# A change to a kernel

A Trainium2 kernel in raw Bass. Each change is traced through the code before it is run; then its result is given, and at the end why.

## The inputs

From the reference program:

~~~python
kernel_name = 'mk_xattn_ffn_d4_seqx_r8_3784f4'
~~~

The reference program's inputs, by name, type and shape:

~~~text
x: float32 [8, 256, 128]
ctx_1024: float32 [8, 512, 128]
fside_BxS2_0: float32 [8, 512]
mask_Bx1xSxS2_ik0: int32 [8, 1, 256, 512]
mask_BxS2_bf1: bool [8, 512]
L0_ffn_router_w: float32 [16, 128]
L0_ffn_router_b: float32 [16]
L0_ffn_w1: float32 [512, 128]
L0_ffn_b1: float32 [512]
L0_ffn_w2: float32 [128, 512]
L0_ffn_b2: float32 [128]
L1_xattn_Wv: float32 [128, 128]
L1_xattn_Wk: float32 [128, 128]
L1_xattn_Wq: float32 [128, 128]
L1_xattn_Wo: float32 [128, 128]
L1_xattn_bo: float32 [128]
L1_ffn_norm1_w: float32 [128]
L1_ffn_w1: float32 [512, 128]
L1_ffn_act_scale: float32 [1]
L1_ffn_act_bias: float32 [1]
L1_ffn_norm2_w: float32 [512]
L1_ffn_w2: float32 [128, 512]
L2_xattn_Wq: float32 [1024, 128]
L2_xattn_Wkv: float32 [2048, 128]
L2_xattn_Wout: float32 [128, 1024]
L2_xattn_b_out: float32 [128]
L2_ffn_wqkv: float32 [2, 128, 1536]
L2_ffn_q_scale: float32 [2, 64]
L2_ffn_k_scale: float32 [2, 64]
L2_ffn_wo: float32 [2, 512, 128]
L2_ffn_ln_g: float32 [2, 128]
L2_ffn_ln_b: float32 [2, 128]
L2_ffn_w1: float32 [2, 128, 682]
L2_ffn_b1: float32 [2, 682]
L2_ffn_w2: float32 [2, 341, 128]
L2_ffn_b2: float32 [2, 128]
L3_xattn_wq: float32 [128, 128]
L3_xattn_bq: float32 [128]
L3_xattn_wk: float32 [128, 128]
L3_xattn_bk: float32 [128]
L3_xattn_wv: float32 [128, 128]
L3_xattn_bv: float32 [128]
L3_xattn_wo: float32 [128, 128]
L3_xattn_bo: float32 [128]
L3_ffn_clip_x: float32 [1]
L3_ffn_clip_down: float32 [1]
L3_ffn_w_gate: float32 [352, 128]
L3_ffn_w_up: float32 [352, 128]
L3_ffn_w_down: float32 [128, 352]
~~~

## The kernel

This version passes the check below. Parts that the changes do not touch are left out, as marked.

~~~python
import numpy as np
import concourse.bass as bass
from concourse import mybir
from contextlib import ExitStack
F32 = mybir.dt.float32
BF16 = mybir.dt.bfloat16
I32 = mybir.dt.int32
U8 = mybir.dt.uint8
ACT = mybir.ActivationFunctionType
ALU = mybir.AluOpType
AX = mybir.AxisListType
P = 128
B = 8
D = 128
S = 256
KV = 512
TPB = S // P
CPB = KV // P
NT = B * TPB
PAIRS = B // 2
AHEAD = 2
HEADS = 16
# ... lines 23 to 26 left out
        self.sem = ctx.enter_context(nc.semaphore(name))
        self.before = 0
    def after(self, n):
        return self.sem, n + self.before
class Ring:
# ... lines 32 to 47 left out
    def empty(self, i, u, m):
        s, n = self.at(i, u, m)
        return self.drained[s].after(n + 1)
# ... lines 51 to 59 left out
class Machine:
    def __init__(self, nc, ctx, dram):
# ... lines 62 to 76 left out
        self.parts_split = sig("parts_split")
# ... lines 78 to 93 left out
        self.passed = sig("passed")
# ... lines 95 to 116 left out
        self.zeroed = sig("zeroed")
        self.h_moved = sig("h_moved")
        self.step = sig("step")
        self.act_step = sig("act_step")
        self.pool_step = sig("pool_step")
# ... lines 122 to 132 left out
def load_constants(m, ctx):
# ... lines 134 to 138 left out
    at = 0
# ... lines 140 to 144 left out
    with nc.Block() as block:
# ... lines 146 to 156 left out
        def _(pool):
            for s in m.signals:
                if s is not m.loaded:
                    pool.sem_inc(s.sem, 2)
    for s in m.signals:
        s.before += 32 if s is m.loaded else 2
class Norm:
    def __init__(self, m, ctx, tiles, tag, buffers=2, dummies=0):
        self.m, self.tiles = m, tiles
        self.st = sbuf(m, ctx, f"st_{tag}", [P, tiles, 6])
        self.mv = sbuf(m, ctx, f"mv_{tag}", [P, tiles, 2])
        self.ve = sbuf(m, ctx, f"ve_{tag}", [P, tiles])
# ... lines 169 to 178 stand in the diff
            dve.sem_inc(m.passed.sem, 1)
            for j in js:
# ... lines 181 to 187 stand in the diff
                                  ALU.subtract, ALU.mult).then_inc(m.normed.sem, 1)
    def pool(self, pool, b):
        m, half = self.m, self.tiles // 2
        for w in range(2):
            pool.wait_ge(*m.var_eps.after(2 * b + w + 1))
            pool.tensor_tensor(self.rs[:, w * half:w * half + half], self.ve[:, w * half:w * half + half],
                               m.consts["minus_half"][:, 0:half], ALU.pow).then_inc(m.row_rstd.sem, 1)
    def close(self, steps):
        m, t = self.m, self.tiles
        for s, n in ((m.row_stats, t), (m.row_moments, t), (m.var_eps, 2), (m.row_rstd, 2), (m.normed, t)):
            s.before += n * steps
def l0_cross_attention(m):
    nc, d, x, k = m.nc, m.dram, m.x, m.consts
    with ExitStack() as ctx:
        sb = lambda name, shape, dt=F32: sbuf(m, ctx, f"{name}_l0x", shape, dt)
        norm = Norm(m, ctx, NT, "l0x", buffers=1)
        ctxT = sb("ctxT", [P, (B + 1) * KV])
        rows = sb("rows", [P, (B + 1) * CPB, D])
        xnT = sb("xnT", [P, (B + 2) * S])
        xs = [sb(f"xs{u}", [P, S]) for u in range(2)]
        nmax, sums, inv = sb("nmax", [P, 2, TPB]), sb("sums", [P, 2, TPB]), sb("inv", [P, 2, TPB])
        probs = [sb(f"probs{j}", [P, KV]) for j in range(TPB)]
        pT = [sb(f"pT{j}", [P, CPB, P]) for j in range(TPB)]
        TURNS = NT // 4
        ring = Ring([psum(m, ctx, f"ring{n}_l0x", [P, 512]) for n in range(2)], m.filled, m.drained, 0, lead=TURNS)
        first = lambda f: (0, 0, f - ring.lead)
        s_ps = [psum(m, ctx, f"s_ps{j}_l0x", [P, KV]) for j in range(TPB)]
        t_ps = [psum(m, ctx, f"t_ps{j}_l0x", [P, KV]) for j in range(TPB)]
        y_ps = [psum(m, ctx, f"y_ps{u}_l0x", [P, TPB * D]) for u in range(2)]
        with nc.Block() as block:
            @block.sync
            def _(sp):
                for b in range(B + 1):
                    if b >= 2:
                        sp.wait_ge(*m.streamed[b % 2].after(32 * (b // 2)))
                    sp.dma_start(ctxT[:, b * KV:(b + 1) * KV], d["ctxT"][:, b * KV:(b + 1) * KV]).then_inc(m.streamed[b % 2].sem, 16)
                    sp.dma_start(rows[:, b * CPB:(b + 1) * CPB, :], d["ctx"][b * KV:(b + 1) * KV, :].rearrange("(c p) d -> p c d", p=P))\
# ... lines 225 to 228 left out
            def _(pool):
                pool.memset(xnT[:, B * S:], 0.0).then_inc(m.zeroed.sem, 1)
                norm.pool(pool, 0)
            @block.vector
            def _(dve):
                norm.vector(dve, 0, 0, lambda j: x[:, j, :])
# ... lines 235 to 239 left out
                with dve.Fori(0, PAIRS) as i:
                    for u in range(2):
# ... lines 242 to 250 left out
                        for j in range(TPB):
                            ins = dve.scalar_tensor_tensor(out=x[:, TPB * b + j, :], in0=y_ps[u][:, j * D:(j + 1) * D],
                                                           scalar=inv[:, u, j:j + 1], in1=x[:, TPB * b + j, :],
                                                           op0=ALU.mult, op1=ALU.add)
# ... lines 255 to 257 left out
            def _(act):
                turn_all(m, None, act, ring, first, None, xnT)
# ... lines 260 to 263 left out
                act.wait_ge(*m.zeroed.after(1))
                for f in range(TURNS):
                    act.wait_ge(*ring.empty(*first(f)))
                for b in range(2):
                    act.activation(xs[b][:], xnT[:, b * S:(b + 1) * S], ACT.Copy).then_inc(m.h_moved.sem, 1)
                for j in range(TPB):
                    exponential(0, 0, j)
                with act.Fori(0, PAIRS) as i:
                    for u in range(2):
                        b = 2 * i + u
                        act.activation(xs[u][:], xnT[:, bass.ds((b + 2) * S, S)], ACT.Copy).then_inc(m.h_moved.sem, 1)
# ... lines 275 to 312 left out
def turn_all(m, pe, act, ring, first, src, dst, at0=0):
    for f in range(NT // 4):
        at = first(at0 + f)
# ... lines 316 to 324 left out
def l0_block_ffn(m):
# ... lines 326 to 328 left out
    T, BT = B * S, 512
    STEPS, TS = T // BT, BT // P
    with ExitStack() as ctx:
        sb = lambda name, shape, dt=F32: sbuf(m, ctx, f"{name}_l0f", shape, dt)
        norm = Norm(m, ctx, NT, "l0f", buffers=1)
# ... lines 334 to 336 left out
        xnT = sb("xnT", [P, T])
# ... lines 338 to 343 left out
        TURNS = NT // 4
# ... lines 345 to 347 left out
        ring = Ring([psum(m, ctx, f"ring{n}_l0f", [P, BT]) for n in range(4)], m.filled, m.drained, HC // 2, lead=TURNS + 1)
        first = lambda f: (0, 0, f - ring.lead)
# ... lines 350 to 352 left out
        with nc.Block() as block:
            @block.sync
            def _(sp):
                for dst, src in ((router[:], d["L0_ffn_router_w"]), (router_b[:], d["L0_ffn_router_b"]), (w1[:], d["L0_ffn_w1"]),
                                 (b2[:], d["L0_ffn_b2"].rearrange("o (p n) -> (o p) n", n=1)),
                                 (w2[:], d["L0_ffn_w2"].rearrange("(c p) d -> p c d", p=P))):
                    sp.dma_start(dst, src).then_inc(m.loaded.sem, 16)
# ... lines 360 to 364 left out
            def _(pool):
                pool.memset(chosenT[:], 0.0).then_inc(m.zeroed.sem, 1)
                norm.pool(pool, 0)
            @block.vector
            def _(dve):
# ... lines 370 to 376 left out
                dve.wait_ge(*ring.empty(*at))
                dve.sem_inc(m.passed.sem, 1)
# ... lines 379 to 383 left out
                dve.sem_inc(m.passed.sem, 1)
# ... lines 385 to 388 left out
                for c in range(HC):
                    dve.wait_ge(*ring.empty(STEPS - 1, 0, HID + c))
                with dve.Fori(0, STEPS) as i:
                    for c in range(HC):
                        cols = hT[:, c, bass.ds(i * BT, BT)]
                        dve.wait_ge(*ring.full(i, 0, SPREAD + c))
                        dve.tensor_tensor(cols, ring.bank(0, SPREAD + c)[:], cols, ALU.mult).then_inc(ring.drains(0, SPREAD + c), 1)
                with dve.Fori(0, STEPS // 2) as i:
                    for u in range(2):
                        dve.wait_ge(*m.turned.after(2 * i + u + 1))
                        tiles = x[:, bass.ds(TS * (2 * i + u), TS), :]
# ... lines 400 to 403 left out
            def _(act):
# ... lines 405 to 411 left out
                act.wait_ge(*m.zeroed.after(1))
# ... lines 413 to 421 left out
            def _(pe):
# ... lines 423 to 426 left out
                for f in range(TURNS):
                    pe.wait_ge(*ring.empty(*first(f)))
                for j in range(NT):
                    out = ring.bank(*at[1:])[:, j * NB:(j + 1) * NB]
                    pe.matmul(out, k["ones"][0:1, :], router_b[:], start=True, stop=False)
                    ins = pe.matmul(out, xnT[:, j * P:(j + 1) * P], router[:], start=False, stop=True)
                ins.then_inc(ring.fills(*at[1:]), 1)
                with pe.Fori(0, STEPS) as i:
                    for c in range(HC):
                        pe.wait_ge(*ring.free(i, 0, HID + c))
                        pe.matmul(ring.bank(0, HID + c)[:], w1[:, c * P:(c + 1) * P], xnT[:, bass.ds(i * BT, BT)], start=True, stop=True)\
# ... lines 438 to 446 left out
                for w in range(2):
                    pe.wait_ge(*ring.empty(0, 0, CHOICE + w))
# ... lines 449 to 453 left out
                with pe.Fori(0, STEPS // 2) as i:
                    for u in range(2):
                        for c in range(HC):
                            pe.wait_ge(*ring.empty(2 * i + u, 0, SPREAD + c))
# ... lines 458 to 467 left out
        norm.close(1)
        ring.close(2 + STEPS * HC)
        for s, n in ((m.loaded, 16 * (5 + HC)), (m.step, 2 * NT + 2), (m.zeroed, 1), (m.mask_ready, 1), (m.pv_done, STEPS), (m.pv_copied, STEPS),
                     (m.turned, STEPS), (m.x_updated, STEPS)):
            s.before += n
def head_attention(m, tag, hd, wq, wk, wv, wo, bo, bq=None, bk=None, bv=None, mask=None, key_mask=None, key_bias=None):
    nc, d, x, k = m.nc, m.dram, m.x, m.consts
    small = hd == D // HEADS
    G = 4 if small else 2
    NG = HEADS // G
    W = P // G
    NK = 1 if small else NG
    VW = HEADS * W
# ... lines 481 to 486 left out
    TURNS = B * S // 512
# ... lines 488 to 490 left out
    Q = OUT + 1
    K = Q + (0 if small else HEADS * S // 512)
    V = K + (1 if small else 0)
    GROUP = V + VF
    PER = GROUP + NG
    after = {SUMS: 2, OUT: 14 if small else 9}
    after.update({SPREAD + n: 3 + DEEP + n for n in range(OUT - SPREAD)})
    after.update({K: 0} if small else {Q + n: 10 + n for n in range(V - Q)})
# ... lines 499 to 502 left out
    assert max(after[f] for f in range(Q, V)) < UNITS - DEEP and max(after[f] for f in range(GROUP)) < UNITS - 1
    with ExitStack() as ctx:
        norm = Norm(m, ctx, NT, tag, buffers=1)
# ... lines 506 to 508 left out
        wo_s = sb("wo", [P, NG, D])
        bo_s = sb("bo", [1, D])
        ctxT = [sb(f"ctxT{u}", [P, KV]) for u in range(2)]
        xnT = sb("xnT", [P, (B + 1) * S])
        q = [sb(f"q{u}", [P, HEADS, S], BF16 if small else F32) for u in range(2)]
        v = [sb(f"v{u}", [P, CPB, VW]) for u in range(2)]
        nmax = sb("nmax", [P, 2, UNITS])
        sums = sb("sums", [P, 2, TPB, HEADS])
        inv = sb("inv", [P, TPB * HEADS])
        inv_rest, nothing = sb("inv_rest", [P, TPB * HEADS]), sb("nothing", [P, TPB * HEADS])
        inv_parts = sb("inv_parts", [P, TPB, 3, HEADS], BF16)
        invT = sb("invT", [P, S], BF16)
# ... lines 521 to 527 stand in the diff
            q_all = sb("q_all", [P, (B + 1) * S])
            k_all = sb("k_all", [P, KV])
# ... lines 530 to 548 stand in the diff
            key_u8 = sb("key_u8", [P, (B + 1) * KV], U8)
            zeros += [key_u8[:, B * KV:]]
        if masked:
            mask_b = [sb(f"mask_b{u}", [P, TPB if mask is not None else 1, KV], BF16) for u in range(2)]
            minus_s = [sb(f"minus_s{n}", [P, KV]) for n in range(DEEP)]
        KBW = B * KV // P
# ... lines 555 to 569 stand in the diff
        s_ps = [psum(m, ctx, f"s_ps{n}_{tag}", [P, KV]) for n in range(DEEP)]
        t_ps = [psum(m, ctx, f"t_ps{n}_{tag}", [P, KV]) for n in range(2)]
        if not small:
            folds = s_ps + t_ps
            QUART = HEADS // 4
            folded_heads = lambda n: wqk[:, n // 2 * 2 * QUART + n % 2:n // 2 * 2 * QUART + 2 * QUART:2, :]
        turn = lambda i, u, f: (i, u, order.index(f))
        prepared = lambda f: first(0) if small and f == K else (0, 0, f - GROUP)
        last_turn = lambda i, u: (i - 1 + u, 1 - u)
        def bank_before(b_i, u, c):
            g = c // (G * TPB) - 2
            return turn(b_i, u, GROUP + g) if g >= 0 else turn(*last_turn(b_i, u), GROUP + NG + g)
        first = lambda f: (0, 0, f - ring.lead)
# ... lines 583 to 587 left out
        cols512 = lambda f: slice(512 * f, 512 * f + 512)
        with nc.Block() as block:
            @block.sync
            def _(sp):
                def stream(b, u):
                    sp.dma_start(ctxT[u][:], d["ctxT"][:, bass.ds(b * KV, KV)]).then_inc(m.streamed[u].sem, 16)
# ... lines 594 to 596 left out
                for dst, src in ((wk_s[:], wk), (wq_s[:], wq)):
                    sp.dma_start(dst, src.rearrange("(g p) n -> p g n", p=P)).then_inc(m.qk_loaded.sem, 16)
                for u in range(2):
                    stream(u, u)
                loads = [(wv_s[:], wv), (bo_s[:], bo)]
                if key_bias is not None:
                    loads.append((kb[:], key_bias.rearrange("o (p n) -> (o p) n", p=P)))
                if not small:
                    loads.append((wo_s[:], wo.rearrange("(g p) n -> p g n", p=P)))
                if bq is not None:
                    loads += [(bq_s[:], bq.rearrange("o (p n) -> (o p) n", n=1)),
                              (bk_s[:], bk.rearrange("o (p n) -> (o p) n", n=1))]
                if key_mask is not None:
                    loads.append((key_u8[:, 0:B * KV], key_mask[0].partition_broadcast(P)))
                for dst, src in loads:
# ... lines 612 to 618 stand in the diff
                    n += G
                if bv is not None:
                    for h in range(G):
                        sp.dma_start(bv_s[W * h:W * h + hd, :], bv[hd * h:hd * (h + 1), :])\
                            .then_inc(m.loaded.sem, 16)
                    n += G
                assert n == NLOAD
                if key_bias is not None:
                    sp.wait_ge(*m.parts_ready.after(1))
                    for r in range(3):
                        sp.dma_start(bias_rows[r:r + 1, 0:B * KV], kb_part[:, r, :]).then_inc(m.rows_moved.sem, 16)
                    sp.wait_ge(*m.rows_moved.after(48))
                def stack(i, u):
                    b = 2 * i + u + 1
                    sp.wait_ge(*m.parts_split.after(2 * b + 1))
                    for w in range(2):
# ... lines 635 to 640 stand in the diff
                            sp.dma_start(q[1 - u][64 * w + row:64 * w + row + hd, w:HEADS:2, :],
                                         parts[64 * w:64 * w + 64, of_q, KV:KV + S]).then_inc(m.stacked[1 - u].sem, 16)
                        if key_bias is not None:
                            sp.dma_start(kT[1 - u][64 * w + BIAS:64 * w + BIAS + 3, :, :],
# ... lines 645 to 650 stand in the diff
                    for u in range(2):
                        if small:
                            sp.wait_ge(*ring.full(*turn(i, u, GROUP)))
                        else:
                            sp.wait_ge(*m.scores_ready.after(UNITS * (2 * i + u + 1)))
                        stream(2 * i + u + AHEAD, u)
                        if small:
                            stack(i, u)
                for u in range(2):
                    sp.wait_ge(*m.streamed[u].after(per_load * (PAIRS + 1)))
                    if small:
# ... lines 662 to 695 stand in the diff
                    pool.wait_ge(*m.sums_inverted.after(b + 1))
                    pool.tensor_tensor(part(0), heads(inv), heads(nothing), ALU.add).then_inc(m.inv_step.sem, 1)
                    pool.wait_ge(*m.inv_step.after(3 * b + 1))
                    pool.tensor_tensor(heads(inv_rest), heads(inv), part(0), ALU.subtract).then_inc(m.inv_step.sem, 1)
                    pool.wait_ge(*m.inv_step.after(3 * b + 2))
                    pool.tensor_tensor(part(1), heads(inv_rest), heads(nothing), ALU.add).then_inc(m.inv_step.sem, 1)
# ... lines 702 to 708 stand in the diff
                    pool.wait_ge(*m.zeroed.after(NFIRST + len(later_zeros) + n))
                    pool.sem_inc(m.passed.sem, 1)
                    pool.memset(t, 1.0).then_inc(m.zeroed.sem, 1)
                pool.wait_ge(*m.zeroed.after(NFIRST + NLATER))
                pool.sem_inc(m.passed.sem, 1)
                pool.wait_ge(*m.ready_made.after(1))
                pool.sem_inc(m.passed.sem, 1)
                with pool.Fori(0, PAIRS) as i:
# ... lines 717 to 730 stand in the diff
                    dve.wait_ge(*m.turned.after(1))
                    dve.tensor_copy(bo_s[:], t_ps[0][0:1, 0:D]).then_inc(m.step.sem, 1)
                    done += 1
                if bq is not None:
                    dve.tensor_scalar(bq_s[:], bq_s[:], hd ** -0.5, None, ALU.mult).then_inc(m.step.sem, 1)
                    done += 1
                if key_bias is not None:
                    for r in range(2):
                        dve.tensor_copy(kb_part[:, r, :], kb[:]).then_inc(m.step.sem, 1)
                        dve.wait_ge(*m.step.after(done + 1))
                        dve.tensor_tensor(kb[:], kb[:], kb_part[:, r, :], ALU.subtract).then_inc(m.step.sem, 1)
                        dve.wait_ge(*m.step.after(done + 2))
                        done += 2
                    dve.tensor_copy(kb_part[:, 2, :], kb[:]).then_inc(m.step.sem, 1)
                    done += 1
                dve.wait_ge(*m.step.after(done))
# ... lines 747 to 752 stand in the diff
                        if f == SPREAD:
                            dve.wait_ge(*ring.empty(*turn(*last_turn(i, u), PER - 1)))
                        dve.wait_ge(*ring.full(*at))
                        g = 2 * (f - SPREAD)
                        og = o[1 - u][:, g:g + 2, :].rearrange("p g t -> p (g t)")
                        dve.tensor_tensor(og, ring.bank(*at[1:])[:], og, ALU.mult).then_inc(ring.drains(*at[1:]), 1)
                    if f == OUT:
                        dve.wait_ge(*ring.full(*at))
                        rows = m.x_padded[:, bass.ds(TPB * (2 * i + u), TPB), :]
                        dve.tensor_tensor(rows, ring.bank(*at[1:])[:, 0:TPB * D].rearrange("p (t d) -> p t d", d=D), rows, ALU.add)\
                            .then_inc(ring.drains(*at[1:]), 1)
                    if V <= f < GROUP:
# ... lines 765 to 768 left out
                        else:
                            c, half = divmod(f - V, VW // 512)
                            dve.tensor_copy(v[1 - u][:, c, cols512(half)], ring.bank(*at[1:])[:]).then_inc(ring.drains(*at[1:]), 1)
                def convert_mask(i, u):
# ... lines 773 to 776 left out
                    else:
                        of = key_u8[:, bass.ds(b * KV, KV)].unsqueeze(1)
# ... lines 779 to 785 left out
                for f in range(V, GROUP):
                    drain(-1, 1, f, prepared(f))
                with dve.Fori(0, PAIRS) as i:
                    for u in range(2):
                        b = 2 * i + u
                        invert_sums(b, u)
                        for n in range(UNITS + DEEP):
# ... lines 793 to 798 left out
                            if n < UNITS:
                                dve.wait_ge(*m.scores_ready.after(UNITS * b + n + 1))
                                if masked:
                                    if n == 0:
                                        dve.wait_ge(*m.mask_ready.after(b + 1))
                                    dve.sem_inc(m.passed.sem, 1)
                                    dve.tensor_tensor_reduce(out=minus_s[n % DEEP][:], in0=s_ps[n % DEEP][:],
                                                             in1=mask_b[u][:, n % TPB if mask is not None else 0, :], scale=-1.0,
                                                             scalar=3e38, op0=ALU.add, op1=ALU.min,
# ... lines 808 to 811 left out
                            if DEEP <= n:
                                for f in due[n - DEEP]:
                                    drain(i, u, f, turn(i, u, f))
# ... lines 815 to 820 left out
            def _(act):
                def drain(i, u, f, at):
# ... lines 823 to 825 left out
                    if f == SUMS:
                        act.wait_ge(*ring.full(*at))
                        act.activation(invT[0:3 * HEADS, :], ring.bank(*at[1:])[0:3 * HEADS, 0:S], ACT.Copy).then_inc(ring.drains(*at[1:]), 1)
                    if Q <= f < K:
# ... lines 830 to 833 left out
                    if K <= f < V:
                        act.wait_ge(*ring.full(*at))
                        to = k_all[:]
# ... lines 837 to 840 left out
                if small:
                    act.wait_ge(*m.loaded.after(16 * NLOAD))
                    drain(-1, 1, K, prepared(K))
# ... lines 844 to 848 left out
                for f in range(TURNS):
                    at = first(T0 + f)
                    act.wait_ge(*ring.full(*at))
                    act.activation(xnT[:, cols512(f)], ring.bank(*at[1:])[:], ACT.Copy).then_inc(ring.drains(*at[1:]), 1)
                if small:
                    act.wait_ge(*m.ready_made.after(1))
                    for f in range(TURNS):
# ... lines 856 to 860 left out
                        else:
                            act.activation(q_all[:, cols512(f)], ring.bank(*at[1:])[:], ACT.Identity, bias=bq_s[:, 0:1],
                                           scale=hd ** -0.5).then_inc(ring.drains(*at[1:]), 1)
                for f in range(V if small else Q, GROUP):
                    drain(-1, 1, f, prepared(f))
                with act.Fori(0, PAIRS) as i:
                    for u in range(2):
                        b = 2 * i + u
                        for n in range(UNITS + DEEP):
# ... lines 870 to 881 left out
                            if DEEP <= n:
                                for f in due[n - DEEP]:
                                    drain(i, u, f, turn(i, u, f))
                        for f in due[UNITS]:
                            drain(i, u, f, turn(i, u, f))
# ... lines 887 to 889 left out
            def _(pe):
# ... lines 891 to 896 left out
                def fill(i, u, f, at):
# ... lines 898 to 905 left out
                    elif f < OUT:
                        if f == SPREAD:
                            pe.wait_ge(*ring.empty(at[0], at[1], at[2] + (order.index(SUMS) - order.index(SPREAD) if i is not PAIRS else -1)))
# ... lines 909 to 913 left out
                    elif f == OUT:
                        pe.wait_ge(*ring.free(*at))
                        pe.wait_ge(*ring.empty(at[0], at[1], at[2] + (order.index(OUT - 1) - order.index(OUT) if i is not PAIRS else -1)))
# ... lines 917 to 939 left out
                    else:
# ... lines 941 to 946 left out
                        else:
                            c, half = divmod(f - V, VW // 512)
# ... lines 949 to 975 left out
                for f in range(TURNS if small else 0):
                    at = first(T0 + TURNS + f)
                    pe.wait_ge(*ring.empty(*first(T0 + f)))
# ... lines 979 to 984 left out
                for f in range(max(0, TURNS - RING), TURNS):
                    pe.wait_ge(*ring.empty(*first(T0 + f)))
                for f in range(V if small else Q, GROUP):
                    fill(-1, 1, f, prepared(f))
                for f in range(max(V, GROUP - RING), GROUP):
                    pe.wait_ge(*ring.empty(*prepared(f)))
                for n in range(DEEP):
                    scores(0, 0, n)
                with pe.Fori(0, PAIRS) as i:
                    for u in range(2):
                        b = 2 * i + u
                        for n in range(UNITS):
# ... lines 997 to 1004 left out
                            else:
                                if n + DEEP == UNITS:
                                    for f in range(max(Q, V - RING), V):
                                        pe.wait_ge(*ring.empty(*turn(i, u, f)))
# ... lines 1009 to 1011 left out
                        for f in range(max(V, GROUP - 4), GROUP):
                            pe.wait_ge(*ring.empty(*turn(i, u, f)))
# ... lines 1014 to 1037 left out
def l3_cross_attention(m):
    d = m.dram
    head_attention(m, "l3x", 8, d["L3_xattn_wq"], d["L3_xattn_wk"], d["L3_xattn_wv"], d["L3_xattn_wo"], d["L3_xattn_bo"],
                   bq=d["L3_xattn_bq"], bk=d["L3_xattn_bk"], bv=d["L3_xattn_bv"], key_bias=d["time_bias"])
def l1_bit_ffn(m):
# ... lines 1043 to 1046 left out
    TS = NT // STEPS
    EPS_NORM, EPS_Q, QMAX = 1e-8, 1e-5, 127.0
    with ExitStack() as ctx:
        sb = lambda name, shape, dt=F32: sbuf(m, ctx, f"{name}_l1f", shape, dt)
        norm = Norm(m, ctx, NT, "l1f", buffers=1)
# ... lines 1052 to 1057 left out
        small = lambda name: [sb(f"{name}{s}", [P, NT]) for s in range(2)]
# ... lines 1059 to 1075 left out
        with nc.Block() as block:
            @block.sync
            def _(sp):
                for dst, src in ((w[:, 0, :], d["L1_ffn_w1"]),
# ... lines 1080 to 1084 left out
                    sp.dma_start(dst, src).then_inc(m.loaded.sem, 16)
                sp.wait_ge(*m.loaded.after(96))
            @block.gpsimd
            def _(pool):
# ... lines 1089 to 1091 left out
                with pool.Fori(0, STEPS) as i:
                    rows = bass.ds(TS * i, TS)
                    pool.wait_ge(*m.squares_ready.after(i + 2))
                    pool.sem_inc(m.passed.sem, 1)
                    pool.tensor_tensor(rr[1][:, rows], ms[1][:, rows], k["minus_half"][:, 0:TS], ALU.pow).then_inc(m.powers_ready.sem, 1)
            @block.vector
            def _(dve):
                norm.vector(dve, 0, 0, lambda j: x[:, j, :])
                dve.wait_ge(*m.loaded.after(96))
                dve.tensor_reduce(wsum[:], w[:], AX.X, ALU.add, apply_absolute_value=True).then_inc(m.ready_made.sem, 1)
# ... lines 1102 to 1106 left out
                for n in range(2):
                    dve.tensor_scalar(w[:, n, :], w[:, n, :], wscale[:, n:n + 1], MAGIC, ALU.mult, ALU.add).then_inc(m.step.sem, 1)
                dve.wait_ge(*m.step.after(4))
                dve.tensor_scalar(w[:], w[:], MAGIC, 1.0, ALU.subtract, ALU.min).then_inc(m.step.sem, 1)
# ... lines 1111 to 1135 left out
                def round_rows(s, at, tiles, tile, r, dst, rows):
                    for j in range(tiles):
                        row = r[:, tile(j), :]
                        dve.tensor_scalar(row, row, qs[s][:, tile(j)], MAGIC, ALU.mult, ALU.add).then_inc(m.step.sem, 1)
                    dve.wait_ge(*m.step.after(at + tiles))
                    dve.tensor_scalar(dst[:, rows, :], r[:, rows, :], MAGIC, QMAX, ALU.subtract, ALU.min).then_inc(m.x_quantised.sem, 1)
# ... lines 1142 to 1160 left out
            def _(act):
# ... lines 1162 to 1169 left out
                def square_hidden(i):
                    act.wait_ge(*m.scales_ready.after(1))
                    for j in range(TS):
                        act.wait_ge(*m.scores_ready.after(TS * i + j + 1))
                        act.sem_inc(m.passed.sem, 1)
                        act.activation(h[:, bass.ds(TS * i + j, 1), :].rearrange("p t n -> p (t n)"), h_ps[j][:], ACT.Relu,
                                       scale=cc[0][:, bass.ds(TS * i + j, 1)]).then_inc(m.act_step.sem, 1)
                    rows = h[:, bass.ds(TS * i, TS), :]
                    act.wait_ge(*m.act_step.after(TS * (i + 1)))
                    act.sem_inc(m.passed.sem, 1)
                    act.activation(rows, rows, ACT.Square).then_inc(m.h_squared.sem, 1)
                    act.wait_ge(*m.h_squared.after(i + 1))
                    act.sem_inc(m.passed.sem, 1)
                    act.activation(rows, rows, ACT.Identity, scale=gain[:, 0:1], bias=offset[:, 0:1]).then_inc(m.squared_affine.sem, 1)
                    act.wait_ge(*m.squared_affine.after(i + 1))
                    act.sem_inc(m.passed.sem, 1)
# ... lines 1186 to 1239 left out
def shift_tokens(m, pe, dve, act, ring, first, hb):
    x, k = m.x, m.consts
    half, tiles = D // 2, NT // 2
    if dve is not None:
        dve.tensor_copy(hb[:, :, 0:half], x[:, :, 0:half]).then_inc(m.unshifted.sem, 1)
    for w in range(2):
        at = first(w)
# ... lines 1247 to 1255 left out
def local_attention(m, layer):
    nc, d, x, k = m.nc, m.dram, m.x, m.consts
    NH, HD = 8, 64
    INNER = NH * HD
    NG = NH // 2
# ... lines 1261 to 1264 left out
    TURN = QK + 2 * TPB
    V = TURN + 2 * TPB
# ... lines 1267 to 1269 left out
    GROUP = OUT + 1
    PER = GROUP + NG
    after = {QK: 0, QK + 1: 0, QK + 2: 1, QK + 3: 2, SUMS: 2, TURN: 2, TURN + 1: 3, TURN + 2: 3, TURN + 3: 4, SPREAD: 5,
             SPREAD + 1: 5, V: 6, V + 1: 6, OUT: 7}
# ... lines 1274 to 1276 left out
    SHIFTS, TURNS = 2, NT // 4
    AHEAD_OF_LOOP = [(0, f) for f in range(SUMS)] + [(1, f) for f in range(QK, TURN)]
    CHAIN = 3 * TPB
    with ExitStack() as ctx:
# ... lines 1281 to 1294 left out
        kT = [sb(f"kT{u}", [P, NG, S]) for u in range(2)]
# ... lines 1296 to 1298 left out
        inv, inv_rest, nothing = [sb(n, [P, TPB * NH]) for n in ("inv", "inv_rest", "nothing")]
        inv_parts = sb("inv_parts", [P, TPB, 3, HEADS], BF16)
        invT = sb("invT", [P, S], BF16)
# ... lines 1302 to 1305 left out
        ring = Ring([psum(m, ctx, f"ring{n}_l2a{layer}", [P, 512]) for n in range(RING)], m.filled, m.drained, PER,
                    lead=SHIFTS + TURNS + len(AHEAD_OF_LOOP))
        s_ps = [psum(m, ctx, f"s_ps{n}_l2a{layer}", [P, 512]) for n in range(DEEP)]
        t_ps = [psum(m, ctx, f"t_ps{n}_l2a{layer}", [P, 512]) for n in range(2)]
        first = lambda f: (0, 0, f - ring.lead)
        prepared = lambda b, f: first(SHIFTS + TURNS + AHEAD_OF_LOOP.index((b, f)))
        turn = lambda i, u, f: (i, u, order.index(f))
# ... lines 1313 to 1315 left out
        with nc.Block() as block:
# ... lines 1317 to 1325 left out
            def _(pool):
                zeros = [hT[:, B * S:], o[1][:], nothing[:], inv_parts[:], invT[:]] + [t[:] for t in q]
# ... lines 1328 to 1367 left out
            def _(dve):
# ... lines 1369 to 1439 left out
                with dve.Fori(0, PAIRS) as i:
                    for u in range(2):
                        b = 2 * i + u
                        at = lambda f: turn(i, u, f)
                        for n in range(NH + DEEP):
# ... lines 1445 to 1451 left out
                            if n < NH:
                                dve.wait_ge(*m.scores_ready.after(NH * b + n + 1))
                                dve.sem_inc(m.passed.sem, 1)
                                for j, cols in enumerate(TILES):
                                    dve.tensor_tensor_reduce(out=minus_s[n % DEEP][:, cols], in0=s_ps[n % DEEP][:, cols], in1=k["band"][:, cols],
                                                             scale=-1.0, scalar=3e38, op0=ALU.add, op1=ALU.min,
# ... lines 1458 to 1477 left out
            def _(act):
# ... lines 1479 to 1483 left out
                def drain(i, u, f, at):
# ... lines 1485 to 1489 left out
                    if TURN <= f < V and (f - TURN) % 2 == 0:
                        cols = slice((f - TURN) // 2 * P, ((f - TURN) // 2 + 1) * P)
# ... lines 1492 to 1649 left out
def gelu_ffn(m, layer):
# ... lines 1651 to 1654 left out
    T, BT = B * S, 512
    NB, TB = T // BT, BT // P
    with ExitStack() as ctx:
        sb = lambda name, shape, dt=F32: sbuf(m, ctx, f"{name}_l2f{layer}", shape, dt)
        norm = Norm(m, ctx, NT, f"l2f{layer}", buffers=1)
# ... lines 1660 to 1670 left out
        SHIFTS, TURNS = 2, NT // 4
        ring = Ring([psum(m, ctx, f"ring{n}_l2f{layer}", [P, BT]) for n in range(2 * NC)], m.filled, m.drained, NC,
                    lead=SHIFTS + TURNS)
        y_ps = [psum(m, ctx, f"y_ps{u}_l2f{layer}", [P, BT]) for u in range(2)]
        yT_ps = ring.banks[0:2]
        first = lambda f: (0, 0, f - ring.lead)
        assert PAIRS == NB
        with nc.Block() as block:
# ... lines 1679 to 1696 left out
            def _(dve):
# ... lines 1698 to 1710 left out
                with dve.Fori(0, NB // 2) as i:
                    for u in range(2):
                        n = 2 * i + u
                        dve.wait_ge(*m.turned.after(n + 1))
                        tiles = x[:, bass.ds(TB * n, TB), :]
# ... lines 1716 to 1719 left out
            def _(act):
                shift_tokens(m, None, None, act, ring, first, hb)
                act.wait_ge(*m.loaded.after(16 * NLOAD))
                for f in range(TURNS):
                    at = first(SHIFTS + f)
                    act.wait_ge(*ring.full(*at))
                    act.activation(hT[:, f * BT:(f + 1) * BT], ring.bank(*at[1:])[:], ACT.Identity, bias=lb[:, 0:1],
                                   scale=lg[:, 0:1]).then_inc(ring.drains(*at[1:]), 1)
# ... lines 1728 to 1774 left out
def l2_local_transformer(m):
    nc, x = m.nc, m.x
    with ExitStack() as ctx:
        norm = Norm(m, ctx, NT, "l2t", buffers=1, dummies=TPB)
# ... lines 1779 to 1802 left out
def l3_quantised_ffn(m):
    nc, d, x, k = m.nc, m.dram, m.x, m.consts
    I = 352
# ... lines 1806 to 1808 left out
    T = B * S
    BT = 512
    NB, TB = T // BT, BT // P
    with ExitStack() as ctx:
        sb = lambda name, shape, dt=F32: sbuf(m, ctx, f"{name}_l3f", shape, dt)
        norm = Norm(m, ctx, NT, "l3f", buffers=1)
# ... lines 1815 to 1822 left out
        top, peak, scale = sb("top", [P, 2]), sb("peak", [1, 2]), sb("scale", [P, 2])
# ... lines 1824 to 1832 left out
        with nc.Block() as block:
# ... lines 1834 to 1848 left out
            def _(dve):
# ... lines 1850 to 1916 left out
                with dve.Fori(0, NB // 2) as i:
                    for u in range(2):
# ... lines 1919 to 1923 left out
                        tiles = x[:, bass.ds(TB * n, TB), :]
# ... lines 1925 to 1954 left out
            def _(pe):
# ... lines 1956 to 1980 left out
                with pe.Fori(0, NB) as n:
                    for c, r in enumerate(ROWS):
                        if c == 0:
                            pe.wait_ge(*m.hidden_ready.after(NC * n))
                        cols = bass.ds(n * BT, BT)
# ... lines 1986 to 2026 left out
def shape_constants():
# ... lines 2028 to 2044 left out
    half = np.arange(0, 64, 2, dtype=f)
# ... lines 2046 to 2051 left out
    scale = (base[None, :] ** power[:, None]).astype(f)
    scale = np.concatenate([scale, scale], -1)
# ... lines 2054 to 2106 left out
~~~

## The check

Each version is built for the chip and then run in the instruction-level simulator with its race detector on. The run must end, and the outputs must be finite and agree with the reference within bounds. A version can fail by a data race, a semaphore race, a deadlock, NaN or inf, wrong values, a read of memory that it has not written, or a refusal by the build. The simulator fills memory that was never written with NaN and refuses most reads of bytes that still belong to an earlier tile.

## Change 1, to the kernel above

~~~diff
--- before.py
+++ after.py
@@ -169,10 +169,13 @@
         self.rs = sbuf(m, ctx, f"rs_{tag}", [P, tiles])
         self.padded = [sbuf(m, ctx, f"xn{u}_{tag}", [P, dummies + tiles, D]) for u in range(buffers)]
         self.xn = [t[:, dummies:, :] for t in self.padded]
+        self.halves = [range(w * tiles // 2, (w + 1) * tiles // 2) for w in range(2)]
     def vector(self, dve, b, u, src):
+        self.moments(dve, b, src)
+        self.scale(dve, b, u, src)
+    def moments(self, dve, b, src):
         m, half = self.m, self.tiles // 2
-        halves = [range(w * half, w * half + half) for w in range(2)]
-        for w, js in enumerate(halves):
+        for w, js in enumerate(self.halves):
             for j in js:
                 dve.bn_stats(self.st[:, j, :], src(j)).then_inc(m.row_stats.sem, 1)
             dve.wait_ge(*m.row_stats.after(half * (2 * b + w + 1)))
@@ -181,7 +184,9 @@
                 dve.bn_aggr(self.mv[:, j, :], self.st[:, j, :]).then_inc(m.row_moments.sem, 1)
             dve.wait_ge(*m.row_moments.after(half * (2 * b + w + 1)))
             dve.tensor_scalar(self.ve[:, js.start:js.stop], self.mv[:, js.start:js.stop, 1], LN_EPS, None, ALU.add).then_inc(m.var_eps.sem, 1)
-        for w, js in enumerate(halves):
+    def scale(self, dve, b, u, src):
+        m = self.m
+        for w, js in enumerate(self.halves):
             dve.wait_ge(*m.row_rstd.after(2 * b + w + 1))
             for j in js:
                 dve.tensor_scalar(self.xn[u][:, j, :], src(j), self.mv[:, j, 0:1], self.rs[:, j:j + 1],
@@ -521,7 +526,7 @@
         probs = [sb(f"probs{n}", [P, KV]) for n in range(DEEP)]
         pT = [sb(f"pT{n}", [P, G, CPB, S]) for n in range(2)]
         o = [sb(f"o{u}", [P, NG, S]) for u in range(2)]
-        first_zeros, later_zeros, zeros = [], [], [o[1][:], xnT[:, B * S:], nothing[:], invT[:]]
+        padded, first_zeros, later_zeros, zeros = [], [], [], [o[1][:], xnT[:, B * S:], nothing[:], invT[:]]
         if small:
             PAIR = HEADS // 2
             kT = [sb(f"kT{u}", [P, PAIR, KV], BF16) for u in range(2)]
@@ -530,19 +535,18 @@
             rest = sb("rest", [P, KV + S])
             parts = sb("parts", [P, 3, KV + S], BF16)
             zero = sb("zero", [P, KV])
-            first_zeros += [wo_s[:], zero[:], kT[0][:]]
-            later_zeros += [kT[1][:]]
-            zeros += [q_all[:, B * S:]] + [t[:] for t in v]
+            padded += [wo_s[:]]
+            first_zeros += [kT[0][:], zero[:], q[0][:]]
+            later_zeros += [kT[1][:], q[1][:]]
+            zeros += [q_all[:, B * S:]]
             STACK = [(0, 0, 0), (8, 0, 1), (16, 1, 0), (24, 1, 1), (48, 0, 2), (56, 2, 0)]
             BIAS = 32
             NSTACK = 4 * len(STACK) + 2 * (key_bias is not None)
-            first_zeros += [q[0][:]]
-            later_zeros += [q[1][:]]
         else:
             wqk = sb("wqk", [P, HEADS, D])
         if bq is not None:
             bq_s, bk_s, bv_s = sb("bq", [P, 1]), sb("bk", [P, 1]), sb("bv", [P, NG])
-            first_zeros = [bv_s[:]] + first_zeros
+            padded += [bv_s[:]]
         if mask is not None:
             mask_i = [sb(f"mask_i{u}", [P, TPB, KV], I32) for u in range(2)]
         if key_mask is not None:
@@ -555,15 +559,16 @@
         if key_bias is not None:
             kb, kb_part = sb("kb", [P, KBW]), sb("kb_part", [P, 3, KBW], BF16)
             bias_rows = sb("bias_rows", [3, (B + 1) * KV], BF16)
-            zeros += [bias_rows[:]]
+            zeros += [bias_rows[:, B * KV:]]
         NLOAD = 2 + (G if small else 1) + (2 + G) * (bq is not None) + (key_mask is not None) + (key_bias is not None)
         NZERO = len(zeros) + 1
         if key_bias is not None:
             ones_of = [[t[64 * w + BIAS:64 * w + BIAS + 3, w:HEADS:2, :] for w in range(2)] for t in q]
         else:
             ones_of = [[], []]
-        NFIRST, NLATER = len(first_zeros) + len(ones_of[0]), len(later_zeros) + len(ones_of[1])
-        NSTEP = NZERO + 2 * (bq is not None) + 5 * (key_bias is not None)
+        NPADDED, NK0 = len(padded), len(padded) + 2
+        NFIRST, NLATER = len(padded) + len(first_zeros) + len(ones_of[0]), len(later_zeros) + len(ones_of[1])
+        NSTEP = NZERO + 2 * (bq is not None) + 5 * (key_bias is not None) + 2 * small
         ring = Ring([psum(m, ctx, f"ring{n}_{tag}", [P, 512]) for n in range(RING)], m.filled, m.drained, PER,
                     lead=TURNS + (TURNS if small else 0) + GROUP - Q)
         T0 = 1 if small else 0
@@ -612,7 +617,7 @@
                     sp.dma_start(dst, src).then_inc(m.loaded.sem, 16)
                 n = len(loads)
                 if small:
-                    sp.wait_ge(*m.zeroed.after(NFIRST))
+                    sp.wait_ge(*m.zeroed.after(NPADDED))
                     for h in range(G):
                         sp.dma_start(wo_s[W * h:W * h + hd, :, :], wo.rearrange("(g h e) n -> h e g n", h=G, e=hd)[h])\
                             .then_inc(m.loaded.sem, 16)
@@ -635,6 +640,8 @@
                         for row, _, of_k in STACK:
                             sp.dma_start(kT[1 - u][64 * w + row:64 * w + row + hd, :, :], parts[64 * w:64 * w + 64, of_k, 0:KV])\
                                 .then_inc(m.stacked[1 - u].sem, 16)
+                    if isinstance(i, int):
+                        sp.wait_ge(*m.zeroed.after(NFIRST))
                     sp.wait_ge(*m.parts_split.after(2 * b + 2))
                     for w in range(2):
                         for row, of_q, _ in STACK:
@@ -645,6 +652,7 @@
                                          bias_rows[:, bass.ds(b * KV, KV)].unsqueeze(1).to_broadcast([3, PAIR, KV]))\
                                 .then_inc(m.stacked[1 - u].sem, 16)
                 if small:
+                    sp.wait_ge(*m.zeroed.after(NK0))
                     stack(-1, 1)
                     sp.wait_ge(*m.zeroed.after(NFIRST + NLATER))
                 with sp.Fori(0, PAIRS) as i:
@@ -662,34 +670,23 @@
                         sp.wait_ge(*m.stacked[u].after(16 * NSTACK * (PAIRS + 1 - u)))
             @block.gpsimd
             def _(pool):
-                for t in first_zeros:
+                for t in padded + first_zeros[:1]:
                     pool.memset(t, 0.0).then_inc(m.zeroed.sem, 1)
-                for n, t in enumerate(ones_of[0]):
-                    pool.wait_ge(*m.zeroed.after(len(first_zeros) + n))
+                norm.pool(pool, 0)
+                def split(i, u, side):
+                    b = 2 * i + u + 1
+                    src, cols = ((k_all[:], slice(0, KV)), (q_all[:, bass.ds(b * S, S)], slice(KV, KV + S)))[side]
+                    at = 6 * b + 3 * side
+                    nothing = zero[:, 0:cols.stop - cols.start]
+                    pool.tensor_tensor(parts[:, 0, cols], src, nothing, ALU.add).then_inc(m.pool_step.sem, 1)
+                    pool.wait_ge(*m.pool_step.after(at + 1))
                     pool.sem_inc(m.passed.sem, 1)
-                    pool.memset(t, 1.0).then_inc(m.zeroed.sem, 1)
-                pool.wait_ge(*m.zeroed.after(NFIRST))
-                pool.sem_inc(m.passed.sem, 1)
-                norm.pool(pool, 0)
-                def split(i, u, at_k):
-                    b = 2 * i + u + 1
-                    pool.wait_ge(*ring.empty(*at_k))
-                    sides = ((k_all[:], slice(0, KV)), (q_all[:, bass.ds(b * S, S)], slice(KV, KV + S)))
-                    for side, (src, cols) in enumerate(sides):
-                        at = 6 * b + 3 * side
-                        nothing = zero[:, 0:cols.stop - cols.start]
-                        pool.tensor_tensor(parts[:, 0, cols], src, nothing, ALU.add).then_inc(m.pool_step.sem, 1)
-                        pool.wait_ge(*m.pool_step.after(at + 1))
-                        pool.sem_inc(m.passed.sem, 1)
-                        pool.tensor_tensor(rest[:, cols], src, parts[:, 0, cols], ALU.subtract).then_inc(m.pool_step.sem, 1)
-                        pool.wait_ge(*m.pool_step.after(at + 2))
-                        pool.tensor_tensor(parts[:, 1, cols], rest[:, cols], nothing, ALU.add).then_inc(m.pool_step.sem, 1)
-                        pool.wait_ge(*m.pool_step.after(at + 3))
-                        pool.tensor_tensor(parts[:, 2, cols], rest[:, cols], parts[:, 1, cols], ALU.subtract)\
-                            .then_inc(m.parts_split.sem, 1)
-                        if isinstance(i, int) and side == 0:
-                            pool.wait_ge(*ring.empty(*first(T0 + 2 * TURNS - 2)))
-                            pool.wait_ge(*ring.empty(*first(T0 + 2 * TURNS - 1)))
+                    pool.tensor_tensor(rest[:, cols], src, parts[:, 0, cols], ALU.subtract).then_inc(m.pool_step.sem, 1)
+                    pool.wait_ge(*m.pool_step.after(at + 2))
+                    pool.tensor_tensor(parts[:, 1, cols], rest[:, cols], nothing, ALU.add).then_inc(m.pool_step.sem, 1)
+                    pool.wait_ge(*m.pool_step.after(at + 3))
+                    pool.tensor_tensor(parts[:, 2, cols], rest[:, cols], parts[:, 1, cols], ALU.subtract)\
+                        .then_inc(m.parts_split.sem, 1)
                 def split_inv(b):
                     part = lambda r: inv_parts[:, :, r, :]
                     heads = lambda t: t[:].rearrange("p (t h) -> p t h", h=HEADS)
@@ -702,7 +699,19 @@
                     pool.wait_ge(*m.inv_step.after(3 * b + 3))
                     pool.tensor_tensor(part(2), heads(inv_rest), part(1), ALU.subtract).then_inc(m.inv_split.sem, 1)
                 if small:
-                    split(-1, 1, prepared(K))
+                    pool.memset(first_zeros[1], 0.0).then_inc(m.zeroed.sem, 1)
+                    pool.wait_ge(*m.zeroed.after(NK0))
+                    pool.wait_ge(*ring.empty(*prepared(K)))
+                    split(-1, 1, 0)
+                    pool.memset(first_zeros[2], 0.0).then_inc(m.zeroed.sem, 1)
+                    for n, t in enumerate(ones_of[0]):
+                        pool.wait_ge(*m.zeroed.after(NK0 + 1 + n))
+                        pool.sem_inc(m.passed.sem, 1)
+                        pool.memset(t, 1.0).then_inc(m.zeroed.sem, 1)
+                    pool.wait_ge(*m.zeroed.after(NFIRST))
+                    for f in range(TURNS - 2, TURNS):
+                        pool.wait_ge(*ring.empty(*first(T0 + TURNS + f)))
+                    split(-1, 1, 1)
                 for t in later_zeros:
                     pool.memset(t, 0.0).then_inc(m.zeroed.sem, 1)
                 for n, t in enumerate(ones_of[1]):
@@ -717,14 +726,17 @@
                     for u in range(2):
                         split_inv(2 * i + u)
                         if small:
-                            split(i, u, turn(i, u, K))
+                            pool.wait_ge(*ring.empty(*turn(i, u, K)))
+                            for side in range(2):
+                                split(i, u, side)
                 split_inv(B)
             @block.vector
             def _(dve):
-                norm.vector(dve, 0, 0, lambda j: x[:, j, :])
+                norm.moments(dve, 0, lambda j: x[:, j, :])
                 for t in zeros:
                     dve.memset(t, 0.0).then_inc(m.step.sem, 1)
                 dve.memset(sums[:, 1], 1.0).then_inc(m.step.sem, 1)
+                norm.scale(dve, 0, 0, lambda j: x[:, j, :])
                 done = NZERO
                 dve.wait_ge(*m.loaded.after(16 * NLOAD))
                 if bv is not None:
@@ -747,6 +759,12 @@
                 if key_bias is not None:
                     dve.engine_nop().then_inc(m.parts_ready.sem, 1)
                 dve.engine_nop().then_inc(m.ready_made.sem, 1)
+                if small:
+                    for t in v:
+                        dve.memset(t[:], 0.0).then_inc(m.step.sem, 1)
+                    done += len(v)
+                    dve.wait_ge(*m.step.after(done))
+                    dve.sem_inc(m.passed.sem, 1)
                 assert done == NSTEP
                 def drain(i, u, f, at):
                     if SPREAD <= f < OUT:
~~~

### Trace

1. Hunks in order.
 - `Norm`: `vector` becomes `moments` plus `scale`, with `self.halves`.
 - Zero lists: `wo_s` and `bv_s` move to `padded`; `first_zeros` becomes `kT[0]`, `zero`, `q[0]`; `v` leaves `zeros`.
 - `bias_rows` is cleared only in `[:, B * KV:]`.
 - Counts `NPADDED`, `NK0`, `NFIRST`, `NLATER`, `NSTEP`.
 - Sync queue: waits on `zeroed` at `NPADDED`, `NK0` and `NFIRST`.
 - Pool: `norm.pool` comes earlier, `split` is per side, memsets are interleaved.
 - DVE: memsets of `zeros` sit between `moments` and `scale`; `v` is cleared after `ready_made`.

2. `Norm`. For 16 tiles, `w * tiles // 2` gives ranges 0..7 and 8..15, as before. `moments` ends each half with the `row_moments` wait and the `var_eps` increment. `scale` waits `row_rstd.after(2 * b + w + 1)`, then reads `mv` and `rs`. Both `mv` halves were waited on inside `moments` on the same engine; `rs` comes from Pool under `row_rstd`. The memsets placed between touch none of `st`, `mv`, `ve`, `rs`. Other callers of `vector` get the same sequence.

3. Counts for the small call (l3, with `bq` and `key_bias`). `padded` is `wo_s`, `bv_s`, so `NPADDED`=2 and `NK0`=4. `NFIRST` = 2+3+2 = 7, `NLATER` = 2+2 = 4. The old `first_zeros` had `bv_s`, `wo_s`, `zero`, `kT[0]`, `q[0]`, plus two ones: also 7. The closing total on `zeroed` therefore need not change.

4. Pool increments on `zeroed`: `wo_s` 1, `bv_s` 2, `kT[0]` 3, then `norm.pool`, `zero` 4, the K split, `q[0]` 5, ones 6 and 7, later zeros 8 and 9, ones 10 and 11. The first ones memset waits `NK0 + 1 + 0`=5, the second waits 6, and then Pool waits 7. The later ones wait 7+2=9 and 10, and the final wait is 11. Each agrees.

5. Can the wait for 2 on the sync queue be met by `kT[0]` instead of `bv_s`, since three memsets are issued with no wait between? The Trainium skill's GPSIMD page says that Pool completion needs all eight cores done, and that a core starts instruction N+1 only after its share of N. So memset 3 cannot complete on all cores before memset 2 has. With a single incrementing engine whose queue is strict FIFO, value 2 means `wo_s` and `bv_s` are cleared. The DMAs into `wo_s` and `bv_s` follow that wait.

6. First K split. Pool waits `zeroed.after(NK0)`, so `zero` is complete, then `ring.empty(*prepared(K))`, so `k_all` is written by ACT. With b=0 and side 0, `at`=0: the waits are `pool_step` 1, 2, 3, then `parts_split` becomes 1. For side 1 `at`=3: waits 4, 5, 6, then `parts_split` 2. For the loop's last b=8, `at` is 48 and 51, and `parts_split` reaches 18. `stack` waits 2b+1 and 2b+2: 1 and 2 first, 17 and 18 last. These match. Side 1 uses other columns of `parts` and `rest` than side 0, so it needs no wait for side 0's last write.

7. First Q split. `q_all[:, 0:S]` is needed. The old wait was on `first(T0 + 2 * TURNS - 2)` and `-1`; the new one is `first(T0 + TURNS + f)` with f=2, 3, the same turns 7 and 8. It still precedes the `q_all` reads. In the loop, `ring.empty(*turn(i, u, K))` comes before both sides, as before. The pad `q_all[:, B*S:]` is read at b=8, after Pool's `ready_made` wait.

8. `stack(-1, 1)` writes `kT[0]` by DMA. The line before it waits `NK0`, which covers memset 3. It writes `q[0]` only after `zeroed.after(NFIRST)` and `parts_split` 2, so the zeros and ones are in place. `isinstance(i, int)` is true for i=-1. In the loop i is a register value, and the wait for 11 before the loop covers `kT[1]` and `q[1]`. Rows of `STACK` (0, 8, 16, 24, 48, 56, each eight long) do not meet ones rows 32..34. PE's use of these tiles follows the `stacked` counts; its exact wait line is left out and was not altered.

9. `bias_rows`. The three DMAs write columns 0:4096, and DVE clears 4096:4608. `stack` at b=8 reads exactly the cleared part. The sync queue waits `parts_ready`, which DVE raises after `dve.wait_ge(*m.step.after(done))` covering every memset of `zeros`. Columns 0:4096 are read after `rows_moved.after(48)`. No byte is unwritten.

10. `v` is cleared after `ready_made`. Does another engine write or read `v` on the strength of `ready_made`? DVE's `drain` takes every f in `V <= f < GROUP`, and it follows `dve.wait_ge(*m.step.after(done))` after the memsets. ACT also calls its `drain` for V..GROUP, but its printed branches cover SUMS, Q..K and K..V. Several of its lines are left out, and the DVE branch already owns the banks. PE reads `v[0]` after the printed `ring.empty(*prepared(f))` waits, and `v[1]` after the drains of the u=0 turn; both are DVE increments later than the clears.

11. `NSTEP`. `zeros` loses two entries, `NZERO` falls by 2, and `+ 2 * small` returns them; `done += len(v)` precedes the assertion. The intermediate waits `done + 1` and `done + 2` start from the reduced `NZERO`, and the `v` increments come after them, so no count is met early.

12. Could the new order close a cycle? Pool's `norm.pool` needs only DVE's `moments`. DVE's `scale` needs `row_rstd`. The sync queue needs 2 on `zeroed`, reached before `norm.pool`, so every load issues before its `parts_ready` wait. DVE then reaches `parts_ready` and `ready_made` from loads and PE. ACT's K drain needs loads; its `q_all` drains need `ready_made`. Pool's K split needs ACT; its Q split needs the `q_all` drains. The sync queue's waits at 4 and 7 need only those Pool steps, and Pool before its loop waits on nothing that the sync queue posts after `stack`. No cycle shows.

13. Removed wait: Pool's `zeroed.after(NFIRST)` before `norm.pool`. It guarded reads of `zero` by `split`; the `NK0` wait now does that. `norm.pool` reads `minus_half` and `ve`, not the cleared tiles. In the non-small call `padded` and `first_zeros` are empty unless biases are given, and the slice `first_zeros[:1]` is legal.

14. The added operands are SBUF memsets on DVE and Pool, tiles that were already cleared on those engines. There is no new allocation.

15. Forecast: no fault was found. The riskiest access is the DMA into `wo_s` and `bv_s` under the partial count 2, closed by Pool's in-order completion; next is the late clear of `v`, closed by DVE's own `step` wait. The version is expected to pass, with the left-out ACT and PE lines as the remaining doubt.

Verdict before the run: it passes the check (chance of passing: 80 in 100).

### Result

The version passed the check.

## Why change 1 passed

A near version failed with a data race:

~~~text
RaceCondition: Single-core race (core 0)
WRITE(v0_l1x) without proper synchronization with prior op WRITE(v0_l1x) which is DVE instruction #274, but this WRITE is only synchronized with DVE instructions through #273.
Prior Instruction I-1588 : DVE Memset out=[dt.float32@v0_l1x_set:[[2048, 128], [1, 2048]]] mode=Const constant=0 
Current Instruction I-1593 : DVE TensorCopy wait:S[bank1_filled]>=19 out=[dt.float32@v0_l1x_set:[[2048, 128], [32, 64], [1, 8]]] in=[dt.float32@ring1_l1x_set:[[512, 128], [1, 512]]]  update:S[bank1_drained]++1
~~~

From that version to this one:

~~~diff
--- before.py
+++ after.py
@@ -569,5 +569,5 @@
         NPADDED, NK0 = len(padded), len(padded) + 2
         NFIRST, NLATER = len(padded) + len(first_zeros) + len(ones_of[0]), len(later_zeros) + len(ones_of[1])
-        NSTEP = NZERO + 2 * (bq is not None) + 5 * (key_bias is not None)
+        NSTEP = NZERO + 2 * (bq is not None) + 5 * (key_bias is not None) + 2 * small
         ring = Ring([psum(m, ctx, f"ring{n}_{tag}", [P, 512]) for n in range(RING)], m.filled, m.drained, PER,
                     lead=TURNS + (TURNS if small else 0) + GROUP - Q)
@@ -709,4 +709,5 @@
                         pool.sem_inc(m.passed.sem, 1)
                         pool.memset(t, 1.0).then_inc(m.zeroed.sem, 1)
+                    pool.wait_ge(*m.zeroed.after(NFIRST))
                     for f in range(TURNS - 2, TURNS):
                         pool.wait_ge(*ring.empty(*first(T0 + TURNS + f)))
@@ -761,5 +762,8 @@
                 if small:
                     for t in v:
-                        dve.memset(t[:], 0.0)
+                        dve.memset(t[:], 0.0).then_inc(m.step.sem, 1)
+                    done += len(v)
+                    dve.wait_ge(*m.step.after(done))
+                    dve.sem_inc(m.passed.sem, 1)
                 assert done == NSTEP
                 def drain(i, u, f, at):
~~~

The place most easily broken is the late clear of `v`. It left `zeros`, whose memsets were covered in the passing kernel by `dve.wait_ge(*m.step.after(done))`, and now comes after that wait. `drain` writes the same tiles on the same engine soon after.

This version counts both memsets on `m.step`, adds `done += len(v)`, and waits before any drain. `+ 2 * small` keeps `assert done == NSTEP` true: `done += len(v)` adds the two entries of `v`. The Pool wait that the diff also adds is on `zeroed`, which neither instruction of the message uses.

The near version issued a bare `dve.memset(t[:], 0.0)`. Its message names the pair: Memset I-1588 writes all 2048 elements per partition of `v0_l1x`, and TensorCopy I-1593 writes 64 runs of 8 elements, 32 apart, inside them. The wait printed with the copy is on `bank1_filled`, and the message says that the copy was synchronized with DVE instructions only through #273, while the memset was #274.

The deciding rule comes from the message: the race detector does not take program order on DVE as ordering two writes of the same bytes. The Trainium skill's VectorE page measures the related read-after-write case as stale without a semaphore between two consecutive ops, and clean with one op in between; it gives no write-after-write measurement. Whether the near version goes wrong on a chip is not run.

The trace in hindsight. The forecast was right. Step 10 decided it: DVE's `drain` follows `dve.wait_ge(*m.step.after(done))` after the memsets, the wait missing from the near version; step 11 recounts `NSTEP` correctly.

Step 3 speaks of "the small call" as if l3 were the only one, which is false: `v0_l1x` has 2048 elements per partition, `CPB * VW` with the small `VW` of 512, so l1x is a small call too, and the trace never took its counts. Recounted for l3: `NPADDED` 2, `NK0` 4, `NFIRST` 7, `NLATER` 4; turns 7 and 8; `parts_split` 18; `bias_rows` columns 4096 to 4608.

Step 10 rested partly on left-out lines, the small branch of DVE's `drain` and parts of ACT's, and step 8 on PE's left-out waits. The near message confirms that DVE drains into `v`, and the pass settles those doubts for the simulator only. Step 5's count of 2 likewise passed the checker; on a chip it is not run.

To carry over. When a memset moves past the wait that used to cover it, check that a later overlapping write, even on the same VectorE queue, comes after another wait that covers the memset or after an explicit drain.
